# A change to a kernel

A Trainium2 kernel in Tile for eight cores. Each change is traced through the code before it is run; then its result is given, and at the end why.

## The inputs

From the reference program:

~~~python
kernel_name = 'mk_rec_standalone_d1_rec_r8_a6d737'
~~~

The reference program's inputs, by name, type and shape, before any split over the cores:

~~~text
r_x: bfloat16 [1024, 50, 300]
r_label_embedding: bfloat16 [1024, 200, 300]
L0_rec_w1: bfloat16 [300, 8]
L0_rec_b1: bfloat16 [8]
L0_rec_w2: bfloat16 [8, 1]
L0_rec_w3: bfloat16 [300, 8]
L0_rec_b3: bfloat16 [8]
L0_rec_w4: bfloat16 [8, 1]
L0_rec_w5: bfloat16 [600, 300]
L0_rec_b5: bfloat16 [300]
L0_rec_w6: bfloat16 [300, 300]
L0_rec_b6: bfloat16 [300]
L0_rec_w7: bfloat16 [44850, 300]
L0_rec_b7: bfloat16 [300]
L0_rec_w8: bfloat16 [600, 300]
L0_rec_b8: bfloat16 [300]
L0_rec_v: bfloat16 [300, 4]
~~~

## The kernel

This version passes the check below.

~~~python
import numpy as np
import ml_dtypes
import concourse.bass as bass
from concourse import mybir
from concourse.masks import make_identity
dt = mybir.dt
BF = dt.bfloat16
F32 = dt.float32
OP = mybir.AluOpType
AF = mybir.ActivationFunctionType
AX = mybir.AxisListType
S8 = ("core_a", "core_b", "hbm")
GROUPS = [list(range(8))]
E = 300
T, R = 6, 8
PAD = -4294967295.0
SPLIT = [(3, 12), (3, 12)] + [(3, 12)] * 3 + [(4, 9), (5, 6), (6, 6)]
PIECES = ((0, 3), (3, 6), (6, 8))
QC = ((0, 1), (2, 3))
def input_shard_spec():
    return {"r_x": (S8, None, None), "r_label_embedding": (S8, None, None)}
def _tables():
    blocks = []
    for jb in range(38):
        lo, hi = 1 + R * jb, min(R * jb + R, 299)
        j0 = min(lo, 292)
        for ib in range(50):
            i0 = T * ib
            if i0 >= hi:
                continue
            blocks.append((i0, j0, lo, hi))
    assert len(blocks) <= 1024
    idx = np.zeros((8, 128, 4 + T), np.int32)
    msk = np.zeros((8, 128, T, R), np.float32)
    for n in range(1024):
        c, p = n % 8, n // 8
        i0, j0, lo, hi = blocks[n] if n < len(blocks) else (0, 1, 1, 0)
        idx[c, p, 0], idx[c, p, 1], idx[c, p, 8], idx[c, p, 9] = i0, j0, E + i0, E + j0
        for a in range(T):
            i = i0 + a
            idx[c, p, 2 + a] = i * (599 - i) // 2 + j0 - i - 1
            for t in range(R):
                j = j0 + t
                if lo <= j <= hi and i < j:
                    msk[c, p, a, t] = 1.0
    assert idx.min() >= 0 and idx[:, :, 2:8].max() + R <= 44850
    return idx, msk
def kernel(tc, ins, outs):
    nc = tc.nc
    x, lab, w7 = ins["r_x"], ins["r_label_embedding"], ins["L0_rec_w7"]
    W = {k: ins["L0_rec_" + k] for k in ("w1", "b1", "w2", "w3", "b3", "w4", "w5", "b5", "w6", "b6", "b7", "w8", "b8", "v")}
    idx_np, msk_np = _tables()
    idx_d = nc.inline_tensor(idx_np, name="pair_idx")
    msk_d = nc.inline_tensor(msk_np, name="pair_msk")
    cst = np.zeros((128, 128 + 128), np.float32)
    for p in range(128):
        cst[p, (p % 16) * 8:(p % 16) * 8 + 8] = 1.0
        cst[p, 128 + (p % 8) * 16 + p // 8] = 1.0
    cst_d = nc.inline_tensor(cst.astype(ml_dtypes.bfloat16), name="sel_cst")
    bm_np = np.zeros((100, 6), np.float32)
    bm_np[:50, 0] = 1.0
    bm_np[50:, 1] = 1.0
    for k in range(2):
        for h in range(2):
            bm_np[16 * (k + 1) * h:16 * (k + 1) * (h + 1), 2 + 2 * k + h] = 1.0
    bm_d = nc.inline_tensor(bm_np, name="half_msk")
    hdr = [nc.dram_tensor(f"h_all{q}", [len(QC[q]), E, 256], BF) for q in range(2)]
    with (
        tc.sbuf_pool(name="const", bufs=1) as cp,
        tc.sbuf_pool(name="work", bufs=2) as wk,
        tc.psum_pool(name="ps", bufs=1) as pp,
    ):
        mine = [cp.tile([16, hi - lo, 200], BF, name=f"mine{lo}") for lo, hi in PIECES]
        every = [nc.dram_tensor(f"res_all{lo}", [8, hi - lo, 16, 200], BF) for lo, hi in PIECES]
        frs = [cp.tile([128, E], BF, name=f"fr{s}") for s in range(8)]
        with (
            tc.collective(
                replica_groups=GROUPS,
                shared_outs=[h[:, :, :] for h in hdr] + [f[:] for f in frs] + [e[:, :, :, :] for e in every],
                sems=11 + len(PIECES),
            ) as cc,
        ):
            _body(tc, nc, cc, cp, wk, pp, x, lab, w7, W, idx_d, msk_d, cst_d, bm_d, hdr, mine, every, frs, outs)
def _body(tc, nc, cc, cp, wk, pp, x, lab, w7, W, idx_d, msk_d, cst_d, bm_d, hdr, mine, every, frs, outs):
    V, A, G, P, SP = nc.vector, nc.scalar, nc.gpsimd, nc.tensor, nc.sync
    big = lambda nm: wk.tile([128, 25, E], BF, name=nm, tag="big", bufs=4)
    def psum(shape, dtype, nm, tag="mm", bufs=3):
        return pp.tile(shape, dtype, name=nm, tag=tag, bufs=bufs)
    xq = []
    def load_x(q, parts):
        xt = big(f"xt{q}")[0:100, 0:16, :]
        for lo, hi in parts:
            d = SP.dma_start(out=xt[:, lo:hi, :], in_=x[32 * q + 2 * lo:32 * q + 2 * hi].rearrange("(g t) n e -> (t n) g e", t=2))
        xq.append(xt)
        return d
    w13 = cp.tile([100, 2, 3, 8], BF, name="w13")
    w24 = cp.tile([128, 2, 8], BF, name="w24")
    b13 = cp.tile([64, 2, 8], BF, name="b13")
    it = cp.tile([128, 4 + T], dt.int32, name="it")
    row = lambda k: W[k].rearrange("t o -> (t o)")[None, :].to_broadcast([128, 8]) if len(W[k].shape) == 2 else W[k][None, :].to_broadcast([128, 8])
    with nc.allow_non_contiguous_dma(reason="small weights"):
        for h, a in enumerate(("w1", "w3")):
            A.dma_start(out=w13[:, h], in_=W[a][:, :].rearrange("(c p) t -> p c t", p=100))
        A.dma_start(out=w24[:, 0], in_=row("w2"))
        load_x(0, ((0, 8), (8, 16)))
        SP.dma_start(out=w24[:, 1], in_=row("w4"))
        load_x(1, ((0, 16),))
        pid = G.partition_id()
        G.dma_start(out=it[:], in_=idx_d[bass.ds(pid, 1), :, :].rearrange("a p n -> (a p) n"))
        for h in range(2):
            for k, a in enumerate((("b1", "w2"), ("b3", "w4"))[h]):
                G.dma_start(out=b13[32 * h:32 * h + 32, k], in_=row(a)[0:32])
    bm = cp.tile([100, 6], F32, name="bm")
    SP.dma_start(out=bm[:], in_=bm_d[:, :])
    w5 = cp.tile([100, 6 * E + 28], BF, name="w5")
    SP.dma_start(out=w5[:, 0:6 * E].rearrange("p (c e) -> p c e", c=6), in_=W["w5"][:, :].rearrange("(c p) e -> p c e", p=100))
    load_x(2, ((0, 16),))
    br = cp.tile([9, 100], BF, name="br")
    for k, b in enumerate(("b5", "b6", "b7")):
        SP.dma_start(out=br[3 * k:3 * k + 3, :], in_=W[b][:].rearrange("(c e) -> c e", c=3))
    load_x(3, ((0, 16),))
    mk = cp.tile([128, T, R], F32, name="mk")
    pid2 = SP.partition_id()
    SP.dma_start(out=mk[:], in_=msk_d[bass.ds(pid2, 1), :, :, :].rearrange("a p n m -> (a p) n m"))
    cs = cp.tile([128, 256], BF, name="cs")
    SP.dma_start(out=cs[:], in_=cst_d[:, :])
    b8 = cp.tile([1, E], BF, name="b8")
    SP.dma_start(out=b8[:], in_=W["b8"][:].rearrange("(o e) -> o e", o=1))
    sel = cs[:, 0:128]
    gat = cs[:, 128:256].rearrange("p (g b) -> p g b", g=8)
    w6 = cp.tile([100, 3, E], BF, name="w6")
    w8 = cp.tile([100, 6, E], BF, name="w8")
    lts = []
    st = {}
    def load_label(s_, gate):
        lt = big(f"lt{s_}")
        for lo, hi in ((0, 13), (13, 25)):
            d = SP.dma_start(out=lt[:, lo:hi, :], in_=lab[16 * s_:16 * (s_ + 1), :, :].rearrange("b (g k) u -> (b g) k u", g=8)[:, lo:hi, :])
            if lo == 0:
                tc.add_manual_dep(d.ins, gate.ins.name, mybir.DependencyInfo(mybir.DependencyClass.Sync, mybir.DependencyReason.DATA), reason="keep the DMA queues short for the exchanges")
        lts.append(lt)
    with tc.manual_schedule():
        warm = cp.tile([128, 256], BF, name="warm")
        V.memset(warm[:], 0.0)
        ones = cp.tile([1, 128], BF, name="ones")
        V.memset(ones[:], 1.0)
        ident = cp.tile([128, 128], BF, name="ident")
        make_identity(nc, ident[:])
        idf = cp.tile([100, 100], F32, name="idf")
        make_identity(nc, idf[:])
        V.memset(w5[:, 6 * E:], 0.0)
        base = cp.tile([128, E], BF, name="base")
        V.memset(base[:], 0.0)
        bTb = cp.tile([100, 3], BF, name="bTb")
        xTs = [cp.tile([100, 828], BF, name=f"xT{k}") for k in range(6)]
        for xT in xTs:
            V.memset(xT[:, 800:], 0.0)
        tl = cp.tile([1, 8], F32, name="tl")
        A.activation(tl[:], ones[0:1, 0:8], AF.Exp)
        scb = psum([128, 64, 2, 2], F32, "scb", "res", 1)
        scs = scb[:]
        pw_ = psum([128, 256], F32, "pwarm", "acc", 2)
        def busy(n):
            for _ in range(n):
                P.matmul(pw_[:], lhsT=warm[:, 0:128], rhs=warm[:, 0:256], start=True, stop=True)
        busy(18)
        def mask_ops(q):
            Q = q // 2
            nf = len(QC[Q])
            xu = xq[q].bitcast(dt.uint16)
            if q == QC[Q][0]:
                st["am", Q] = wk.tile([100, 32], F32, name="am")
                st.setdefault(("zz", Q), None)
                if st["zz", Q] is None:
                    st["zz", Q] = wk.tile([100, 2, 64], F32, name="zz")
            am, zz = st["am", Q], st["zz", Q]
            mm = wk.tile([100, 16, 284], dt.uint16, name="mm", tag="prod")
            flat = mm[:].rearrange("p g n -> p (g n)")
            m1, m2, m3, m4 = [flat[:, 16 * o:16 * (o + n)].rearrange("p (g n) -> p g n", g=16) for o, n in ((0, 150), (150, 76), (226, 38), (264, 20))]
            m1h = [lambda e, g=g: e.tensor_tensor(out=m1[:, g], in0=xu[:, g, 0:150], in1=xu[:, g, 150:300], op=OP.bitwise_or) for g in (slice(0, 8), slice(8, 16))]
            if q != 2:
                m1h[1](G)
            if q == 3:
                m1h[0](G)
            yield
            if q < 3:
                m1h[0](V)
            if q == 2:
                yield
            if q == 2:
                m1h[1](V)
                yield
            V.tensor_tensor(out=m2, in0=m1[:, :, 0:76], in1=m1[:, :, 74:150], op=OP.bitwise_or)
            yield
            V.tensor_tensor(out=m3, in0=m2[:, :, 0:38], in1=m2[:, :, 38:76], op=OP.bitwise_or)
            yield
            V.tensor_tensor(out=m4, in0=m3[:, :, 0:20], in1=m3[:, :, 18:38], op=OP.bitwise_or)
            yield
            V.tensor_scalar(m4, m4, 0x7FFF, None, op0=OP.bitwise_and)
            yield
            o = 16 * (q - QC[Q][0])
            V.tensor_reduce(out=am[:, o:o + 16], in_=m4, axis=AX.X, op=OP.max)
            yield
            if q == QC[Q][-1]:
                n = 16 * nf
                V.tensor_scalar(zz[:, 1, 0:2 * n].rearrange("p (h g) -> p h g", h=2), am[:, None, 0:n].to_broadcast([100, 2, n]), 0.0, PAD, op0=OP.is_equal, op1=OP.mult)
            yield
        def step(gen, n=1):
            for _ in range(n):
                next(gen, None)
        pbds = [cp.tile([100, 4, 144 * len(QC[q])], BF, name=f"pbd{q}") for q in range(2)]
        ms = [mask_ops(q) for q in range(4)]
        for q in range(2):
            V.memset(pbds[q][:], 0.0)
        step(ms[0], 1)
        step(ms[1], 1)
        vi = cp.tile([128, T * 4], BF, name="vi")
        vj = cp.tile([128, R * 4], BF, name="vj")
        off = lambda k: bass.IndirectOffsetOnAxis(ap=it[:, k:k + 1], axis=0)
        G.indirect_dma_start(out=vi[:], out_offset=None, in_=W["v"][:, :], in_offset=off(0))
        G.indirect_dma_start(out=vj[:], out_offset=None, in_=W["v"][:, :], in_offset=off(1))
        wt = [cp.tile([128, R, E], BF, name=f"wt{a}") for a in range(T)]
        def load_w7(a):
            st["w7", a] = G.indirect_dma_start(out=wt[a][:].rearrange("p r e -> p (r e)"), out_offset=None, in_=w7[:, :], in_offset=off(2 + a))
        for a in range(4):
            load_w7(a)
        gp = cp.tile([128, T, R, 4], F32, name="gp")
        sela = cp.tile([128, 128, 8], BF, name="sela")
        gg = cp.tile([128, T, R], F32, name="gg")
        def pair_tables():
            vj4 = vj[:].rearrange("p (r c) -> p r c", c=4)
            for a in range(T):
                G.tensor_tensor(out=gp[:, a], in0=vj4, in1=vi[:, None, a * 4:(a + 1) * 4].to_broadcast([128, R, 4]), op=OP.mult)
        def make_sela():
            st["sela"] = G.tensor_copy(sela[:], ident[:, :, None].to_broadcast([128, 128, 8]))
        def pair_g():
            V.tensor_reduce(out=gg[:], in_=gp[:], axis=AX.X, op=OP.add)
            V.tensor_tensor(out=gg[:], in0=gg[:], in1=mk[:], op=OP.mult)
        todo = {0: [], 1: [], 2: []}
        for a_ in range(T):
            for t_ in range(R):
                todo[2 if (a_, t_) in ((4, 5), (5, 1), (5, 5)) else 1 if t_ in (3, 4, 6) or (a_, t_) == (4, 1) else 0].append((a_, t_))
        def scale(eng, n):
            for _ in range(min(n, len(todo[eng]))):
                a, t = todo[eng].pop(0)
                o, sc = wt[a][:, t, :], gg[:, a, t:t + 1]
                if eng == 2:
                    G.tensor_scalar(o, o, sc, None, op0=OP.mult)
                elif eng == 1:
                    A.activation(o, o, AF.Copy, scale=sc)
                else:
                    V.tensor_scalar(o, o, sc, None, op0=OP.mult)
        wab = cp.tile([100, 3, 2, 2], BF, name="wab")
        bz = cp.tile([64, 1], F32, name="bz")
        bT = cp.tile([100, 9], F32, name="bT")
        def score_weights():
            wp = cp.tile([100, 3, 2, 8], F32, name="wp")
            ws = cp.tile([100, 3, 2], F32, name="ws")
            V.tensor_tensor(out=wp[:], in0=w13[:].rearrange("p h c t -> p c h t"), in1=w24[0:100, None].to_broadcast([100, 3, 2, 8]), op=OP.mult)
            V.tensor_reduce(out=ws[:], in_=wp[:], axis=AX.X, op=OP.add)
            V.tensor_copy(wab[:, :, :, 0], ws[:])
            V.tensor_tensor(out=wab[:, :, :, 1], in0=ws[:], in1=wab[:, :, :, 0], op=OP.subtract)
        def score_bias():
            bp = cp.tile([64, 8], F32, name="bp")
            V.tensor_tensor_reduce(out=bp[:], in0=b13[:, 0], in1=b13[:, 1], scale=1.0, scalar=0.0, op0=OP.mult, op1=OP.add, accum_out=bz[:])
        def bias_T():
            pbt = psum([100, 9], BF, "pbt")
            P.transpose(pbt[:], br[:], ident[0:9, 0:9])
            V.tensor_copy(bT[:], pbt[:])
            V.tensor_copy(bTb[:], pbt[:, 6:9])
        def tr(u, cs_=range(3)):
            q, hf = u // 2, u % 2
            for c in cs_:
                pt = psum([100, 8, 100], BF, "pt", *(("acc", 2) if c == 1 else ("tp", 2)))
                if c == 2:
                    busy(2)
                for g in range(8):
                    P.transpose(pt[:, g, :], xq[q][:, 8 * hf + g, c * 100:(c + 1) * 100], ident[0:100, 0:100])
                xT = xTs[3 * hf + c][:, 0:800].rearrange("p (g m) -> p g m", g=8)
                if c == 1 and u not in (2, 3):
                    V.tensor_copy(xT, pt[:])
                else:
                    A.copy(xT, pt[:])
        def score(u):
            for g in range(8):
                for c in range(3):
                    P.matmul(scs[:, 8 * u + g], lhsT=xTs[3 * (u % 2) + c][:, g * 100:g * 100 + 128], rhs=wab[:, c].rearrange("p h l -> p (h l)"), start=(c == 0), stop=(c == 2), skip_group_check=True)
        def zsum(Q):
            n = 16 * len(QC[Q])
            if ("zz", Q) not in st:
                st["zz", Q] = wk.tile([100, 2, 64], F32, name="zz")
            V.tensor_reduce(out=st["zz", Q][:, 0, 0:2 * n].rearrange("p (h g) -> p g h", h=2), in_=scs[0:100, 16 * QC[Q][0]:16 * QC[Q][0] + n], axis=AX.X, op=OP.add)
        def z0(Q):
            nf = len(QC[Q])
            n = 32 * nf
            zz = st["zz", Q]
            zt = psum([64, 2, 100], F32, "zt")
            for k in range(2):
                P.transpose(zt[0:n, k, :], zz[:, k, 0:n], idf[:])
            s = wk.tile([64, 100], F32, name="s")
            A.activation(s[0:n], zt[0:n, 0, :], AF.Exp, bias=bz[0:n])
            st["s", Q] = s, zt
        def z1(Q):
            n = 32 * len(QC[Q])
            s, zt = st["s", Q]
            s2 = wk.tile([64, 2, 50], F32, name="s2")
            nm = wk.tile([64, 2], F32, name="nm")
            for t in range(2):
                V.tensor_tensor_reduce(out=s2[0:n, t], in0=zt[0:n, 1, 50 * t:50 * t + 50], in1=s[0:n, 50 * t:50 * t + 50], scale=-1.0, scalar=3.0e38, op0=OP.add, op1=OP.min, accum_out=nm[0:n, t:t + 1])
            pe = wk.tile([64, 2, 50], F32, name="pe")
            sm = wk.tile([64, 2], F32, name="sm")
            for t in range(2):
                A.activation(pe[0:n, t, :], s2[0:n, t], AF.Exp, scale=-1.0, bias=nm[0:n, t:t + 1], accum_out=sm[0:n, t:t + 1])
            st["pe", Q] = pe, sm
        def z2(Q):
            n = 32 * len(QC[Q])
            pe, sm = st["pe", Q]
            rs = wk.tile([64, 2], F32, name="rs")
            V.reciprocal(rs[0:n], sm[0:n])
            pb = wk.tile([64, 2, 50], BF, name="pb")
            V.tensor_tensor(out=pb[0:n], in0=pe[0:n], in1=rs[0:n, :, None].to_broadcast([n, 2, 50]), op=OP.mult)
            st["pb", Q] = pb
        def z3(Q):
            nf = len(QC[Q])
            n = 32 * nf
            pb = st["pb", Q]
            ptr = psum([100, 64], BF, "ptr")
            P.transpose(ptr[:, 0:n], pb[0:n].rearrange("p t n -> p (t n)"), ident[0:n, 0:n])
            pv = pbds[Q][:].rearrange("p j (i x) -> p j i x", x=36)
            for t in range(2):
                V.tensor_scalar(pv[:, :, :, 2 * t:2 * t + 2], ptr[:, 0:n].rearrange("p (h j i) -> p j i h", h=2, j=4), bm[:, t:t + 1], None, op0=OP.mult)
        def pool_q(Q):
            ni = 4 * len(QC[Q])
            pq = psum([128, E], F32, "pq")
            for i in range(ni):
                for j in range(4):
                    g = ni * j + i
                    P.matmul(pq[32 * j:32 * j + 32, :], lhsT=pbds[Q][:, j, 32 * i:32 * i + 32], rhs=xq[QC[Q][g // 16]][:, g % 16, :], start=(i == 0), stop=(i == ni - 1), tile_position=(0, 32 * j), skip_group_check=True)
            qs = wk.tile([128, E], BF, name="qs")
            A.copy(qs[:], pq[:])
            st["qs", Q] = qs
        def q_tr(Q):
            nf = len(QC[Q])
            qs = st["qs", Q]
            pt = psum([100, 3, 128], BF, "qt")
            for c in range(3):
                P.transpose(pt[:, c, :], qs[:, c * 100:(c + 1) * 100], ident[:])
            qT = wk.tile([100, 2, 3, 64], BF, name="qT")
            pv = pt[:].rearrange("p c (j y h) -> p h c j y", j=4, h=2)
            for h in range(2):
                V.tensor_copy(qT[:, h, :, 0:32 * nf].rearrange("p c (j y) -> p c j y", j=4), pv[:, h, :, :, 0:8 * nf])
            st["qT", Q] = qT
        hTs = [cp.tile([100, 3, 64], BF, name=f"hT{h}") for h in range(2)]
        def dense_h(Q, mid=lambda: None):
            dense_mm(Q)
            dense_out(Q, mid)
        def dense_mm(Q):
            n = 32 * len(QC[Q])
            qT = st["qT", Q]
            ph = st["ph", Q] = psum([128, 3, 64], F32, "ph")
            for c in range(3):
                for k in range(6):
                    P.matmul(ph[:, c, 0:n], lhsT=w5[:, k * E + c * 100:k * E + c * 100 + 128], rhs=qT[:, k // 3, k % 3, 0:n], start=(k == 0), stop=(k == 5))
        def dense_out(Q, mid=lambda: None):
            nf = len(QC[Q])
            n = 32 * nf
            ph = st["ph", Q]
            hq = cp.tile([100, nf, 3, 32], BF, name=f"hq{Q}")
            V.tensor_tensor(out=hq[:].rearrange("p f c b -> p c f b"), in0=ph[0:100, :, 0:n].rearrange("p c (f b) -> p c f b", f=nf), in1=bT[:, 0:3, None, None].to_broadcast([100, 3, nf, 32]), op=OP.add)
            inc = cc.remote_dma_broadcast_einops(hdr[Q][:, :, :].rearrange("f (c p) (r b) -> f c p r b", c=3, r=8), hq[:], remote_sem=cc.sems[Q], repeat="R p f c b -> S f c p R b")
            mid()
            cc.wait_inc(cc.sems[Q], inc, acquire=[hdr[Q][:, :, :]])
            st["hq", Q] = hq
            if Q == 0:
                h_copy(Q)
        def h_copy(Q):
            nf = len(QC[Q])
            n = 32 * nf
            A.copy(hTs[Q][:, :, 0:n].rearrange("p c (f b) -> p f c b", f=nf), st["hq", Q][:])
        hab = {}
        def expand(k):
            src = hdr[k // 2][:, :, :].rearrange("f e n -> (f e) n")
            ha = cp.tile([128, T, 256], BF, name=f"ha{k}")
            hb = cp.tile([128, R, 256], BF, name=f"hb{k}")
            o = (8, 9) if k % 2 else (0, 1)
            st["ha", k] = G.indirect_dma_start(out=ha[:].rearrange("p t b -> p (t b)"), out_offset=None, in_=src, in_offset=off(o[0]))
            st["hb", k] = G.indirect_dma_start(out=hb[:].rearrange("p t b -> p (t b)"), out_offset=None, in_=src, in_offset=off(o[1]))
            hab[k] = ha, hb
        xas = {}
        def make_xa(s_, a):
            q, hf = s_ // 2, s_ % 2
            ha, hb = hab[q]
            xa = wk.tile([128, R, 128], BF, name="xa", bufs=8)
            bv = hb[:].rearrange("p t (r f b) -> p t r f b", r=8, f=2)[:, :, :, hf, :]
            av = ha[:].rearrange("p t (r f b) -> p t r f b", r=8, f=2)[:, :, :, hf, :]
            V.tensor_tensor(out=xa[:].rearrange("p t (r b) -> p t r b", r=8), in0=bv, in1=av[:, a:a + 1].to_broadcast([128, R, 8, 16]), op=OP.mult)
            xas[s_, a] = xa
        tr(0)
        score_weights()
        tr(1)
        step(ms[0], 2)
        score(0)
        tr(2)
        step(ms[0], 5)
        score(1)
        tr(3)
        step(ms[1], 2)
        score(2)
        tr(4, (0,))
        step(ms[1], 5)
        score(3)
        zsum(0)
        tr(4, (2,))
        busy(6)
        step(ms[2], 1)
        score_bias()
        z0(0)
        z1(0)
        tr(4, (1,))
        tr(5, (0,))
        z2(0)
        step(ms[2], 1)
        busy(6)
        z3(0)
        bias_T()
        step(ms[2], 1)
        tr(5, (1,))
        pool_q(0)
        step(ms[2], 2)
        score(4)
        q_tr(0)
        step(ms[2], 2)
        tr(5, (2,))
        pair_tables()
        step(ms[3], 1)
        dense_mm(0)
        dense_out(0)
        step(ms[2], 2)
        score(5)
        expand(0)
        for a in range(4, T):
            load_w7(a)
        expand(1)
        tr(6, (0, 1))
        pair_g()
        tr(6, (2,))
        scale(0, 5)
        tr(7, (0,))
        scale(1, 1)
        score(6)
        scale(0, 5)
        busy(2)
        tr(7, (1, 2))
        scale(1, 2)
        scale(0, 5)
        busy(2)
        score(7)
        scale(1, 6)
        scale(2, 3)
        busy(12)
        scale(0, 5)
        make_xa(0, 0)
        def cross_mm(s_, a):
            if a == 0:
                st["pf", s_] = psum([128, E], F32, "pf", "acc", 2)
            for t in range(R):
                st["cm", s_, a] = P.matmul(st["pf", s_][:], lhsT=xas[s_, a][:, t, :], rhs=wt[a][:, t, :], start=(a == 0 and t == 0), stop=(a == T - 1 and t == R - 1))
        def send_f(s_):
            fs = wk.tile([128, E], BF, name="fs")
            A.copy(fs[:], st["pf", s_][:])
            sem = cc.sems[3 + s_]
            inc = cc.remote_dma_broadcast_einops(frs[s_][:], fs[:], remote_sem=sem, rearrange="R (S b) e -> S (R b) e")
            cc.wait_inc(sem, inc, acquire=[frs[s_][:]])
        def base_bias():
            pbo = psum([1, E], F32, "pbo")
            for c in range(3):
                P.matmul(pbo[:], lhsT=bTb[:, c:c + 1], rhs=w8[:, 3 + c, :], start=(c == 0), stop=(c == 2))
            bo = cp.tile([1, E], BF, name="bo")
            V.tensor_tensor(out=bo[:], in0=pbo[:], in1=b8[:], op=OP.add)
            st["bo"] = bo
        def make_base(h):
            f6 = cp.tile([100, 3, 64], BF, name=f"f6{h}")
            pf6 = psum([100, 3, 64], F32, "pf6")
            for c in range(3):
                for k in range(3):
                    P.matmul(pf6[:, c, :], lhsT=w6[:, k, c * 100:(c + 1) * 100], rhs=hTs[h][:, k, :], start=(k == 0), stop=(k == 2))
            V.tensor_tensor(out=f6[:], in0=pf6[:], in1=bT[:, 3:6, None].to_broadcast([100, 3, 64]), op=OP.add)
            st["f6", h] = f6
        def make_base2(h):
            f6 = st["f6", h]
            pbt_ = psum([128, E], F32, "pbase")
            pb = pbt_[64 * h:64 * h + 64, :]
            kw = dict(tile_position=(0, 64 * h), skip_group_check=True)
            for c in range(3):
                P.matmul(pb, lhsT=f6[:, c, :], rhs=w8[:, c, :], start=(c == 0), stop=False, **kw)
            P.matmul(pb, lhsT=ones[:, 0:64], rhs=st["bo"][:], start=False, stop=True, **kw)
            A.copy(base[64 * h:64 * h + 64], pb)
        def out8_a(s_):
            pT = psum([100, 3, 128], F32, "pT")
            for c in range(3):
                P.matmul(pT[:, c, :], lhsT=frs[s_][:, c * 100:(c + 1) * 100], rhs=sel, start=True, stop=True)
            f7 = wk.tile([100, 3, 128], BF, name="f7")
            st["f7i", s_] = A.copy(f7[:], pT[:])
            st["f7", s_] = f7
        def out8_b(s_):
            f7 = st["f7", s_]
            po = psum([128, E], F32, "po")
            P.matmul(po[:], lhsT=sela[:, 16 * s_:16 * s_ + 16, :].rearrange("p b g -> p (b g)"), rhs=base[:], start=True, stop=False)
            for c in range(3):
                P.matmul(po[:], lhsT=f7[:, c, :], rhs=w8[:, 3 + c, :], start=False, stop=(c == 2))
            ob = wk.tile([128, E], BF, name="ob")
            A.copy(ob[:], po[:])
            st["ob", s_] = ob
            st["rr", s_] = wk.tile([128, 25], F32, name="rr", bufs=4)
            st["prod", s_] = wk.tile([128, 16, E], BF, name="prod", tag="prod")
        def lab_pool(s_, lo, hi):
            lt, ob, prod = lts[s_], st["ob", s_], st["prod", s_]
            NA, NP = SPLIT[s_]
            ks = list(range(NA, NA + NP, 2))
            if hi < 9:
                ks = ks[:len(ks) // 2]
            elif lo:
                ks = ks[len(ks) // 2:]
            for k in ks:
                n = min(2, NA + NP - k)
                st["lp", s_, lo] = G.tensor_tensor(out=prod[:, k:k + n, :], in0=lt[:, k:k + n, :], in1=ob[:, None, :].to_broadcast([128, n, E]), op=OP.mult)
        def lab_mul(s_):
            lt, ob, prod = lts[s_], st["ob", s_], st["prod", s_]
            NA = SPLIT[s_][0]
            V.tensor_tensor(out=prod[:, 0:NA, :], in0=lt[:, 0:NA, :], in1=ob[:, None, :].to_broadcast([128, NA, E]), op=OP.mult)
        def lab_ttr(s_, lo, hi):
            lt, ob, rr = lts[s_], st["ob", s_], st["rr", s_]
            for k in range(max(25 - hi, sum(SPLIT[s_])), 25 - lo):
                junk = wk.tile([128, E], BF, name="junk")
                V.tensor_tensor_reduce(out=junk[:], in0=lt[:, k, :], in1=ob[:], scale=1.0, scalar=0.0, op0=OP.mult, op1=OP.add, accum_out=rr[:, k:k + 1])
        def lab_acc(s_, lo, hi):
            prod, rr = st["prod", s_], st["rr", s_]
            for k in range(lo, min(hi, sum(SPLIT[s_]))):
                junk2 = wk.tile([128, E], BF, name="junk2")
                A.activation(junk2[:], prod[:, k, :], AF.Copy, accum_out=rr[:, k:k + 1])
        def fold_v(s_, lo, hi):
            lt, ob = lts[s_], st["ob", s_]
            V.tensor_tensor(out=lt[:, lo:hi, :], in0=lt[:, lo:hi, :], in1=ob[:, None, :].to_broadcast([128, hi - lo, E]), op=OP.mult)
        def fold_g(s_, lo, hi):
            lt, ob = lts[s_], st["ob", s_]
            for k in range(lo, hi, 2):
                n = min(2, hi - k)
                G.tensor_tensor(out=lt[:, k:k + n, :], in0=lt[:, k:k + n, :], in1=ob[:, None, :].to_broadcast([128, n, E]), op=OP.mult)
        def fold_p(s_, lo, hi, w=15):
            lt = lts[s_]
            pz = psum([128, hi - lo, w], F32, "pz", "tp", 2)
            for c in range(0, E, w):
                P.matmul(pz[:], lhsT=ident[:], rhs=lt[:, lo:hi, c:c + w], start=(c == 0), stop=(c + w == E))
            return pz
        def fold_r(s_, lo, hi, pz):
            with nc.allow_low_precision("rounded once, as the other results are"):
                V.tensor_reduce(out=st["rr", s_][:, lo:hi], in_=pz[:], axis=AX.X, op=OP.add)
        def fold_a(s_, lo, hi):
            lt, rr = lts[s_], st["rr", s_]
            for k in range(lo, hi):
                junk2 = wk.tile([128, E], BF, name="junk2")
                A.activation(junk2[:], lt[:, k, :], AF.Copy, accum_out=rr[:, k:k + 1])
        def fold_t(s_, lo, hi):
            lt, ob, rr = lts[s_], st["ob", s_], st["rr", s_]
            for k in range(lo, hi):
                junk = wk.tile([128, E], BF, name="junk")
                V.tensor_tensor_reduce(out=junk[:], in0=lt[:, k, :], in1=ob[:], scale=1.0, scalar=0.0, op0=OP.mult, op1=OP.add, accum_out=rr[:, k:k + 1])
        def fin_a(s_):
            rb = wk.tile([128, 25], BF, name="rb")
            V.tensor_copy(rb[:], st["rr", s_][:])
            st["rb", s_] = rb
        def fin_b(s_):
            rb = st["rb", s_]
            pres = psum([16, 200], F32, "pres", "res", 1)
            st["pres", s_] = pres
            for g in range(8):
                P.matmul(pres[:, g * 25:(g + 1) * 25], lhsT=gat[:, g, :], rhs=rb[:], start=True, stop=True)
        def fin_c(s_):
            pres = st["pres", s_]
            for i, (lo, hi) in enumerate(PIECES):
                if lo <= s_ < hi:
                    A.copy(mine[i][:, s_ - lo, :], pres[:])
                if s_ == hi - 1:
                    sem = cc.sems[11 + i]
                    inc = cc.remote_dma_broadcast_einops(every[i][:, :, :, :], mine[i][:], remote_sem=sem, repeat="R p s f -> S R s p f")
                    cc.wait_inc(sem, inc, acquire=[every[i][:, :, :, :]])
                    SP.dma_start(out=outs[0][:, :].rearrange("(r s p) k -> r s (p k)", p=16, s=8)[:, lo:hi, :], in_=every[i][:, :, :, :].rearrange("r s p k -> r s (p k)"))
        make_xa(0, 1)
        hooks = {}
        for w_, k in ((w6, "w6"), (w8, "w8")):
            d = SP.dma_start(out=w_[:], in_=W[k][:, :].rearrange("(c p) e -> p c e", p=100))
            tc.add_manual_dep(d.ins, st["ha", 0].ins.name, mybir.DependencyInfo(mybir.DependencyClass.Sync, mybir.DependencyReason.DATA), reason="behind the first exchange")
        def hook(s_, a):
            def add(fn):
                hooks[s_, a] = fn
            return add
        @hook(0, 0)
        def _():
            scale(1, 3)
            make_xa(0, 2)
            make_xa(0, 3)
        @hook(0, 1)
        def _():
            scale(0, 3)
            scale(1, 4)
            make_xa(0, 4)
        @hook(0, 2)
        def _():
            scale(0, 3)
            scale(1, 3)
            make_xa(0, 5)
            load_label(0, st["ha", 1])
        @hook(0, 3)
        def _():
            step(ms[3], 8)
            zsum(1)
        @hook(0, 4)
        def _():
            base_bias()
        @hook(0, 5)
        def _():
            z0(1)
        @hook(1, 0)
        def _():
            z1(1)
            z2(1)
            make_base(0)
        @hook(1, 1)
        def _():
            z3(1)
            make_base2(0)
        @hook(1, 2)
        def _():
            pool_q(1)
        @hook(1, 3)
        def _():
            q_tr(1)
        @hook(1, 4)
        def _():
            dense_h(1)
        @hook(2, 2)
        def _():
            h_copy(1)
        @hook(3, 0)
        def _():
            make_base(1)
        @hook(4, 0)
        def _():
            make_base2(1)
        for s_ in range(8):
            nx = s_ + 1 < 8
            for a in range(T):
                cross_mm(s_, a)
                hooks.get((s_, a), lambda: None)()
                if a == 0:
                    if s_ >= 3:
                        fin_a(s_ - 3)
                    if s_ >= 2:
                        lab_ttr(s_ - 2, 6, 25)
                        lab_acc(s_ - 2, 4, 9)
                if a == 3 and s_ >= 3:
                    fin_b(s_ - 3)
                if nx and s_ == 0:
                    if a == 4:
                        make_xa(1, 0)
                    if a == 5:
                        for k in range(1, 4):
                            make_xa(1, k)
                elif s_ == 1 and a == 0:
                    make_xa(1, 4)
                    make_xa(1, 5)
                if s_ == 3:
                    if a >= 2 and a < 5:
                        make_xa(4, 2 * a - 4)
                        make_xa(4, 2 * a - 3)
                elif nx and a < 4 and s_ > 0:
                    for k in ((0, 1), (2,), (3,), (4,))[a]:
                        make_xa(s_ + 1, k)
                if a == 2 and s_ >= 1:
                    out8_a(s_ - 1)
                    if s_ >= 2:
                        load_label(s_, st["cm", s_, 1] if s_ != 3 else st["hb", 2])
                    if s_ >= 2:
                        lab_acc(s_ - 2, 9, 11)
                if a == 3 and s_ >= 1:
                    out8_b(s_ - 1)
                    if s_ >= 2:
                        lab_acc(s_ - 2, 11, 16)
                    if nx:
                        lab_mul(s_ - 1)
                        lab_pool(s_ - 1, 0, 3)
                        lab_ttr(s_ - 1, 0, 1)
                    else:
                        fold_v(6, 0, 5)
                        fold_v(6, 5, 10)
                        fold_v(6, 10, 15)
                        fold_g(6, 19, 25)
                        fold_t(6, 15, 19)
                if a == 4 and s_ >= 3:
                    fin_c(s_ - 3)
                if a == 4 and nx and s_ > 0 and s_ != 3:
                    make_xa(s_ + 1, 5)
                if a == 4 and s_ >= 1:
                    if nx:
                        lab_ttr(s_ - 1, 1, 6)
                    else:
                        fold_a(6, 0, 2)
            send_f(s_)
            if s_ == 0:
                make_sela()
                load_label(1, st["sela"])
            else:
                if s_ in (2, 3):
                    expand(s_)
                if nx:
                    lab_acc(s_ - 1, 0, 4)
                    lab_pool(s_ - 1, 3, 9)
        fin_a(5)
        pv_ = psum([128, 256], F32, "pv_", "acc", 2)
        def busy2(n):
            for _ in range(n):
                P.matmul(pv_[:], lhsT=warm[:, 0:128], rhs=warm[:, 0:256], start=True, stop=True)
        pz = fold_p(6, 5, 10)
        pz5 = fold_p(6, 10, 15)
        fold_a(6, 2, 5)
        out8_a(7)
        pz6 = fold_p(6, 19, 23)
        busy2(1)
        out8_b(7)
        fold_r(6, 5, 10, pz)
        fold_r(6, 10, 15, pz5)
        fin_b(5)
        fin_c(5)
        fold_a(6, 23, 25)
        fold_r(6, 19, 23, pz6)
        fold_v(7, 0, 5)
        fold_g(7, 20, 25)
        busy2(4)
        fold_v(7, 5, 8)
        z0_ = fold_p(7, 0, 5)
        fin_a(6)
        fold_a(7, 5, 8)
        fold_v(7, 8, 15)
        fin_b(6)
        fold_a(7, 20, 22)
        busy2(2)
        z1_ = fold_p(7, 8, 15)
        fold_v(7, 15, 20)
        fold_r(7, 0, 5, z0_)
        z2_ = fold_p(7, 22, 25)
        fold_r(7, 8, 15, z1_)
        z3_ = fold_p(7, 15, 20)
        fold_r(7, 22, 25, z2_)
        fold_r(7, 15, 20, z3_)
        fin_c(6)
        fin_a(7)
        fin_b(7)
        fin_c(7)
~~~

## The check

Each version is built for the chip and then run in the instruction-level simulator with its race detector on. The run must end, and the outputs must be finite and agree with the reference within bounds. A version can fail by a data race, a semaphore race, a deadlock, NaN or inf, wrong values, a read of memory that it has not written, or a refusal by the build. The simulator fills memory that was never written with NaN and refuses most reads of bytes that still belong to an earlier tile. Tile gives a tile its slot at its first write; tiles of one tag take their slots in the order in which the code first writes them, while other ready work may be reordered; a deadlock over slots is found when the kernel is built.

## Change 1, to the kernel above

~~~diff
--- before.py
+++ after.py
@@ -16,7 +16,7 @@
 PAD = -4294967295.0
 SPLIT = [(3, 12), (3, 12)] + [(3, 12)] * 3 + [(4, 9), (5, 6), (6, 6)]
 PIECES = ((0, 3), (3, 6), (6, 8))
-QC = ((0, 1), (2, 3))
+QC = ((0,), (1,), (2, 3))
 def input_shard_spec():
     return {"r_x": (S8, None, None), "r_label_embedding": (S8, None, None)}
 def _tables():
@@ -64,7 +64,7 @@
         for h in range(2):
             bm_np[16 * (k + 1) * h:16 * (k + 1) * (h + 1), 2 + 2 * k + h] = 1.0
     bm_d = nc.inline_tensor(bm_np, name="half_msk")
-    hdr = [nc.dram_tensor(f"h_all{q}", [len(QC[q]), E, 256], BF) for q in range(2)]
+    hdr = [nc.dram_tensor(f"h_all{q}", [len(QC[q]), E, 256], BF) for q in range(3)]
     with (
         tc.sbuf_pool(name="const", bufs=1) as cp,
         tc.sbuf_pool(name="work", bufs=2) as wk,
@@ -165,7 +165,7 @@
                 P.matmul(pw_[:], lhsT=warm[:, 0:128], rhs=warm[:, 0:256], start=True, stop=True)
         busy(18)
         def mask_ops(q):
-            Q = q // 2
+            Q = min(q, 2)
             nf = len(QC[Q])
             xu = xq[q].bitcast(dt.uint16)
             if q == QC[Q][0]:
@@ -178,17 +178,12 @@
             flat = mm[:].rearrange("p g n -> p (g n)")
             m1, m2, m3, m4 = [flat[:, 16 * o:16 * (o + n)].rearrange("p (g n) -> p g n", g=16) for o, n in ((0, 150), (150, 76), (226, 38), (264, 20))]
             m1h = [lambda e, g=g: e.tensor_tensor(out=m1[:, g], in0=xu[:, g, 0:150], in1=xu[:, g, 150:300], op=OP.bitwise_or) for g in (slice(0, 8), slice(8, 16))]
-            if q != 2:
-                m1h[1](G)
+            m1h[1](G)
             if q == 3:
                 m1h[0](G)
             yield
             if q < 3:
                 m1h[0](V)
-            if q == 2:
-                yield
-            if q == 2:
-                m1h[1](V)
                 yield
             V.tensor_tensor(out=m2, in0=m1[:, :, 0:76], in1=m1[:, :, 74:150], op=OP.bitwise_or)
             yield
@@ -208,9 +203,9 @@
         def step(gen, n=1):
             for _ in range(n):
                 next(gen, None)
-        pbds = [cp.tile([100, 4, 144 * len(QC[q])], BF, name=f"pbd{q}") for q in range(2)]
+        pbds = [cp.tile([100, 4, 144 * len(QC[q])], BF, name=f"pbd{q}") for q in range(3)]
         ms = [mask_ops(q) for q in range(4)]
-        for q in range(2):
+        for q in range(3):
             V.memset(pbds[q][:], 0.0)
         step(ms[0], 1)
         step(ms[1], 1)
@@ -222,7 +217,7 @@
         wt = [cp.tile([128, R, E], BF, name=f"wt{a}") for a in range(T)]
         def load_w7(a):
             st["w7", a] = G.indirect_dma_start(out=wt[a][:].rearrange("p r e -> p (r e)"), out_offset=None, in_=w7[:, :], in_offset=off(2 + a))
-        for a in range(4):
+        for a in range(2):
             load_w7(a)
         gp = cp.tile([128, T, R, 4], F32, name="gp")
         sela = cp.tile([128, 128, 8], BF, name="sela")
@@ -277,7 +272,7 @@
                 for g in range(8):
                     P.transpose(pt[:, g, :], xq[q][:, 8 * hf + g, c * 100:(c + 1) * 100], ident[0:100, 0:100])
                 xT = xTs[3 * hf + c][:, 0:800].rearrange("p (g m) -> p g m", g=8)
-                if c == 1 and u not in (2, 3):
+                if c == 1 and u not in (2, 3, 6, 7):
                     V.tensor_copy(xT, pt[:])
                 else:
                     A.copy(xT, pt[:])
@@ -371,18 +366,19 @@
             mid()
             cc.wait_inc(cc.sems[Q], inc, acquire=[hdr[Q][:, :, :]])
             st["hq", Q] = hq
-            if Q == 0:
+            if Q < 2:
                 h_copy(Q)
         def h_copy(Q):
             nf = len(QC[Q])
             n = 32 * nf
-            A.copy(hTs[Q][:, :, 0:n].rearrange("p c (f b) -> p f c b", f=nf), st["hq", Q][:])
+            o = 32 * (QC[Q][0] % 2)
+            A.copy(hTs[QC[Q][0] // 2][:, :, o:o + n].rearrange("p c (f b) -> p f c b", f=nf), st["hq", Q][:])
         hab = {}
         def expand(k):
-            src = hdr[k // 2][:, :, :].rearrange("f e n -> (f e) n")
+            src = hdr[min(k, 2)][:, :, :].rearrange("f e n -> (f e) n")
             ha = cp.tile([128, T, 256], BF, name=f"ha{k}")
             hb = cp.tile([128, R, 256], BF, name=f"hb{k}")
-            o = (8, 9) if k % 2 else (0, 1)
+            o = (8, 9) if k == 3 else (0, 1)
             st["ha", k] = G.indirect_dma_start(out=ha[:].rearrange("p t b -> p (t b)"), out_offset=None, in_=src, in_offset=off(o[0]))
             st["hb", k] = G.indirect_dma_start(out=hb[:].rearrange("p t b -> p (t b)"), out_offset=None, in_=src, in_offset=off(o[1]))
             hab[k] = ha, hb
@@ -397,68 +393,69 @@
             xas[s_, a] = xa
         tr(0)
         score_weights()
+        pair_tables()
         tr(1)
         step(ms[0], 2)
         score(0)
-        tr(2)
-        step(ms[0], 5)
+        tr(2, (0, 1))
+        step(ms[0], 2)
         score(1)
-        tr(3)
-        step(ms[1], 2)
-        score(2)
-        tr(4, (0,))
-        step(ms[1], 5)
-        score(3)
+        tr(2, (2,))
+        step(ms[0], 3)
         zsum(0)
-        tr(4, (2,))
-        busy(6)
         step(ms[2], 1)
         score_bias()
         z0(0)
+        tr(3, (0,))
+        step(ms[1], 1)
         z1(0)
-        tr(4, (1,))
-        tr(5, (0,))
+        step(ms[1], 1)
+        tr(3, (1,))
         z2(0)
-        step(ms[2], 1)
-        busy(6)
+        busy(2)
+        step(ms[1], 1)
         z3(0)
         bias_T()
-        step(ms[2], 1)
-        tr(5, (1,))
+        score(2)
+        step(ms[1], 1)
         pool_q(0)
-        step(ms[2], 2)
-        score(4)
+        tr(3, (2,))
+        step(ms[1], 2)
         q_tr(0)
-        step(ms[2], 2)
-        tr(5, (2,))
-        pair_tables()
-        step(ms[3], 1)
+        score(3)
+        step(ms[1], 1)
         dense_mm(0)
         dense_out(0)
-        step(ms[2], 2)
+        load_w7(2)
+        expand(0)
+        zsum(1)
+        tr(4, (0,))
+        z0(1)
+        tr(4, (1, 2))
+        pair_g()
+        z1(1)
+        tr(5, (0,))
+        scale(0, 2)
+        z2(1)
+        scale(0, 3)
+        tr(5, (1,))
+        z3(1)
+        scale(1, 2)
+        score(4)
+        pool_q(1)
+        tr(5, (2,))
+        scale(0, 5)
+        q_tr(1)
         score(5)
-        expand(0)
-        for a in range(4, T):
+        scale(1, 1)
+        dense_mm(1)
+        dense_out(1)
+        for a in range(3, T):
             load_w7(a)
         expand(1)
-        tr(6, (0, 1))
-        pair_g()
-        tr(6, (2,))
-        scale(0, 5)
-        tr(7, (0,))
-        scale(1, 1)
-        score(6)
-        scale(0, 5)
-        busy(2)
-        tr(7, (1, 2))
-        scale(1, 2)
-        scale(0, 5)
-        busy(2)
-        score(7)
-        scale(1, 6)
-        scale(2, 3)
-        busy(12)
-        scale(0, 5)
+        scale(1, 3)
+        tr(6)
+        busy(8)
         make_xa(0, 0)
         def cross_mm(s_, a):
             if a == 0:
@@ -596,53 +593,62 @@
             return add
         @hook(0, 0)
         def _():
+            scale(0, 5)
+            scale(1, 4)
+            scale(2, 3)
+            make_xa(0, 2)
+        @hook(0, 1)
+        def _():
+            score(6)
+            scale(0, 5)
             scale(1, 3)
-            make_xa(0, 2)
             make_xa(0, 3)
-        @hook(0, 1)
+            tr(7, (0, 1))
+        @hook(0, 2)
         def _():
             scale(0, 3)
             scale(1, 4)
             make_xa(0, 4)
-        @hook(0, 2)
+            tr(7, (2,))
+            load_label(0, st["ha", 1])
+        @hook(0, 3)
         def _():
             scale(0, 3)
             scale(1, 3)
             make_xa(0, 5)
-            load_label(0, st["ha", 1])
-        @hook(0, 3)
-        def _():
-            step(ms[3], 8)
-            zsum(1)
+            score(7)
         @hook(0, 4)
         def _():
+            step(ms[2], 8)
             base_bias()
         @hook(0, 5)
         def _():
-            z0(1)
+            step(ms[3], 8)
+            zsum(2)
         @hook(1, 0)
         def _():
-            z1(1)
-            z2(1)
+            z0(2)
             make_base(0)
         @hook(1, 1)
         def _():
-            z3(1)
+            z1(2)
+            z2(2)
             make_base2(0)
         @hook(1, 2)
         def _():
-            pool_q(1)
-        @hook(1, 3)
-        def _():
-            q_tr(1)
+            z3(2)
         @hook(1, 4)
         def _():
-            dense_h(1)
-        @hook(2, 2)
-        def _():
-            h_copy(1)
+            pool_q(2)
+        @hook(1, 5)
+        def _():
+            q_tr(2)
+        @hook(2, 1)
+        def _():
+            dense_h(2)
         @hook(3, 0)
         def _():
+            h_copy(2)
             make_base(1)
         @hook(4, 0)
         def _():
~~~

### Trace

1. The diff, hunk by hunk.
 - `QC` gets three groups: (0), (1), (2,3).
 - `hdr` becomes three DRAM tensors with f = 1, 1, 2.
 - `mask_ops` uses `Q = min(q, 2)`. For q = 2 its second half moves from V to G, and the yields change.
 - `pbds` becomes three tiles. Only `load_w7(0)` and `load_w7(1)` are issued early.
 - `tr` sends c = 1 of units 6 and 7 through ScalarE.
 - `h_copy` and `expand` are re-indexed.
 - The prologue is reordered: units 0–3 feed two small exchanges, and `tr(7)` and `score(6)`, `score(7)` move into hooks.
 - The hooks are rewritten: group 2 runs at (0,4) to (2,1), and `h_copy(2)` at (3,0).

2. Semaphores. `sems=11 + len(PIECES)` gives 14. `dense_out` now uses indices 0, 1, 2, `send_f` uses `3 + s_` = 3..10, and the pieces use 11..13. No index is shared. `shared_outs` iterates over `hdr`, so the third tensor is registered.

3. The mask generator. The kept `yield` sits under `if q < 3`. For q < 3 the steps are: G half, V half, m2, m3, m4, and-mask, reduce, zz, which is eight.
 - `ms[0]` is stepped 1+2+2+3 = 8, complete before `zsum(0)`.
 - `ms[1]` is stepped 1+1+1+1+1+2+1 = 8, complete before `zsum(1)`.
 - `ms[2]` is stepped 1, then 8 at (0,4). `ms[3]` needs seven and gets 8 at (0,5), before `zsum(2)`.
 So every zz half is written before `z0` reads it.

4. Tags of the masks. `mm` shares "prod" with bufs=2. mm2 is first written after `ms[0]` has finished, so mm0's slot is free. mm3 at (0,5) follows the end of `ms[1]`. `am` and `zz` have two slots and three tiles; the third is first written at (0,4) or (0,5), long after the first one's last reader. These close.

5. Shapes for nf = 1. `pbd` is [100,4,144] and 144/36 = 4 = i. The last window is 96..128. `ptr[:, 0:32]` splits as h=2, j=4, i=4. `pool_q` has ni = 4, so g = 4j+i ≤ 15. In `q_tr`, `0:8*nf` takes 8 of 16 y, giving 32 columns. `h_copy` writes columns 0 and 32 of `hTs[0]`, and 0..64 of `hTs[1]`. All are in bounds, and the pbd and hq byte totals are unchanged.

6. `expand`: k = 0, 1, 2 use row offsets 0, 1 in their own tensor. k = 3 uses the E-shifted offsets in `hdr[2]`, which has 600 rows. Correct.

7. Scales. `todo` holds 26, 19 and 3 entries. The V calls sum to 2+3+5+5+5+3+3 = 26. The A calls sum to 2+1+3+4+3+4+3 = 20, at least 19. Before `cross_mm(0,0)` ten V and six A scales are issued, which covers a = 0 and 1. (0,0) covers a = 2, (0,1) a = 3, (0,2) a = 4 and (0,3) a = 5. Each precedes its matmul.

8. `xTs` reuse. `tr(2,…)` follows `score(0)`, `tr(3,…)` follows `score(1)`, `tr(6)` follows `score(4)`, and `tr(7,…)` follows `score(5)`; `score(7)` comes after `tr(7,(2,))`. Every score finds its own three pieces.

9. The "big" slots. lt0 needs xt0, whose last reader is `pool_q(0)`; lt1 needs xt1, released after `pool_q(1)` in the prologue; lt2 at (2,2) needs xt2, whose `pool_q(2)` is at (1,4). This closes.

10. Is the bias right in groups of one chunk? `zsum` lays the columns out as "(h g)" with g = 16 for Q = 0 and 1, so rows 0–15 are h = 0 and rows 16–31 are h = 1. `z0` uses `bias=bz[0:n]` with n = 32, but `b13[32 * h:32 * h + 32, k]` puts the h = 1 bias at rows 32–63. Rows 16–31 therefore get b1·w2 instead of b3·w4. The unused `bm` columns 2..5 mark 16-row halves, yet nothing reads them. The values are wrong wherever the two biases differ; whether they do is not shown.

11. PSUM tags: "mm" 3, "acc" 2, "tp" 2, "res" 1, which makes the eight banks that the Trainium skill gives per partition. "acc" is shared by `pw_`, the c = 1 `pt` tiles, `pf` and, at the end, `pv_`.
 - `pw_` is first written by `busy(18)`, and every `busy` writes it again. `tr` itself contains `if c == 2: busy(2)`.
 - In the old code the last `busy(12)` and all of `tr(7)` came before `cross_mm(0,0)`, so `pw_` was finished when `pf` of s = 0 was written.

12. The new order on TensorE is `tr(6)`, `busy(8)`, `cross_mm(0,0)`, hook (0,0), `cross_mm(0,1)`, hook (0,1) with `tr(7, (0, 1))`, `cross_mm(0,2)`, hook (0,2) with `tr(7, (2,))`.
 - `cross_mm(0,0)` gives pf0 the second acc slot. pf0 is held until `A.copy(fs[:], st["pf", s_][:])` in `send_f(0)`, after `cross_mm(0,5)`.
 - `pw_` holds the first acc slot. Its last access is the `busy(2)` inside `tr(7, (2,))`.
 - In between, c = 1 of `tr(7, (0, 1))` asks for a third acc tile.

13. Can that `pt` get a slot? Releasing `pw_` needs `busy(2)`, which follows the transposes on TensorE. Releasing pf0 needs `cross_mm(0,2)` to `(0,5)`, also behind them. If TensorE keeps the written order, as `tc.manual_schedule()` indicates, the transposes wait for a release that stands behind them. Could the builder hoist the ready `busy(2)` over the blocked transposes? That would break the cycle, but inside a manual schedule this is unlikely; `c == 2` also comes in a later hook.

14. The "mm" tag, briefly: `zt` is last read in `z1`, and `pq`, `qt` and `ph` each by their own copy. Group 2's `zt` lives from (1,0) to (1,1) next to `pf6`, so three slots suffice.

15. Weighing. The slot cycle on "acc" among `pw_`, pf0 and the c = 1 tile of `tr(7)` is met while the build allocates slots, before anything runs. The shifted bias of step 10 would come second, as wrong values. The forecast is a deadlock found at build.

Verdict before the run: it deadlocks (chance of passing: 5 in 100).

### Result

The version deadlocked.

~~~text
concourse.bass_interp.DeadlockException: Deadlock detected!
Tile pt_940 (needed by I-941, InstMatmult from kernel.py::273) is waiting for a slot of tag 'acc' of pool 'ps' (bufs=2); all of that tag's slots are held by pf_865, pwarm_194.
If the tiles on a line above must be live at the same time, raise bufs= for their tag or give some of them another tag.
Core 0, ins I-942, InstMatmult from kernel.py::273 deadlocked waiting for instruction I-941, InstMatmult from kernel.py::273 to start in instruction I-942
Core 0, ins I-943, InstMatmult from kernel.py::273 deadlocked waiting for instruction I-942, InstMatmult from kernel.py::273 to start in instruction I-943
Core 0, ins I-945, InstMatmult from kernel.py::273 deadlocked waiting for instruction I-944, InstMatmult from kernels/tile_own_0
~~~

## Trying a fix

Steps 12 and 13 found it: pt_940 is the c = 1 tile of `tr(7, (0, 1))`, pwarm_194 is `pw_`, pf_865 is pf0, on 'acc' with bufs=2. I-941 to I-943 are its transposes. Step 10's bias rows, a separate fault behind it, are mended too.

~~~diff
--- before.py
+++ after.py
@@ -96,5 +96,5 @@
     w13 = cp.tile([100, 2, 3, 8], BF, name="w13")
     w24 = cp.tile([128, 2, 8], BF, name="w24")
-    b13 = cp.tile([64, 2, 8], BF, name="b13")
+    b13 = cp.tile([64, 2, 2, 8], BF, name="b13")
     it = cp.tile([128, 4 + T], dt.int32, name="it")
     row = lambda k: W[k].rearrange("t o -> (t o)")[None, :].to_broadcast([128, 8]) if len(W[k].shape) == 2 else W[k][None, :].to_broadcast([128, 8])
@@ -110,5 +110,6 @@
         for h in range(2):
             for k, a in enumerate((("b1", "w2"), ("b3", "w4"))[h]):
-                G.dma_start(out=b13[32 * h:32 * h + 32, k], in_=row(a)[0:32])
+                for v, m in enumerate((16, 32)):
+                    G.dma_start(out=b13[m * h:m * h + m, v, k], in_=row(a)[0:m])
     bm = cp.tile([100, 6], F32, name="bm")
     SP.dma_start(out=bm[:], in_=bm_d[:, :])
@@ -247,5 +248,5 @@
                     V.tensor_scalar(o, o, sc, None, op0=OP.mult)
         wab = cp.tile([100, 3, 2, 2], BF, name="wab")
-        bz = cp.tile([64, 1], F32, name="bz")
+        bz = cp.tile([64, 2], F32, name="bz")
         bT = cp.tile([100, 9], F32, name="bT")
         def score_weights():
@@ -258,5 +259,6 @@
         def score_bias():
             bp = cp.tile([64, 8], F32, name="bp")
-            V.tensor_tensor_reduce(out=bp[:], in0=b13[:, 0], in1=b13[:, 1], scale=1.0, scalar=0.0, op0=OP.mult, op1=OP.add, accum_out=bz[:])
+            for v, n in enumerate((32, 64)):
+                V.tensor_tensor_reduce(out=bp[0:n], in0=b13[0:n, v, 0], in1=b13[0:n, v, 1], scale=1.0, scalar=0.0, op0=OP.mult, op1=OP.add, accum_out=bz[0:n, v:v + 1])
         def bias_T():
             pbt = psum([100, 9], BF, "pbt")
@@ -267,5 +269,5 @@
             q, hf = u // 2, u % 2
             for c in cs_:
-                pt = psum([100, 8, 100], BF, "pt", *(("acc", 2) if c == 1 else ("tp", 2)))
+                pt = psum([100, 8, 100], BF, "pt", *(("acc", 2) if c == 1 and u < 7 else ("tp", 2)))
                 if c == 2:
                     busy(2)
@@ -294,5 +296,5 @@
                 P.transpose(zt[0:n, k, :], zz[:, k, 0:n], idf[:])
             s = wk.tile([64, 100], F32, name="s")
-            A.activation(s[0:n], zt[0:n, 0, :], AF.Exp, bias=bz[0:n])
+            A.activation(s[0:n], zt[0:n, 0, :], AF.Exp, bias=bz[0:n, Q // 2:Q // 2 + 1])
             st["s", Q] = s, zt
         def z1(Q):
~~~

Unit 7's c = 1 tile now rotates through "tp", whose tiles are freed by ScalarE copies, so TensorE reaches the last `busy(2)` and `pw_` is free before pf of s = 1. PSUM stays at eight banks. Groups 0 and 1 read bias column 0, split at row 16; group 2 reads column 1, split at row 32. The new risks are four more small DMAs, under 100 bytes of SBUF, and an ordering fault in the reordered prologue that the deadlock hid. A pass is likelier. Chance of passing: 80 in 100.

The patched version was refused by the build.

~~~text
(TensorTensor: I-226)Source Kernel "test_kernel:timed_kernel"File "kernel.py",line 181 [ERROR] [NCC_EBIR039] Integer operation bitwise_or with dtype uint16 not supported on Pool engine - This operation/dtype combination is not supported on Pool engine. Bitwise ops (and, or, xor, not) are only supported on DVE for 32-bit integers. abs_value_int is a unary op and not valid for TensorTensor.
~~~

### A second try, on top of the first

The deadlock over 'acc' is no longer reported; the run shows a different fault, which the first report did not name. The build refuses I-226, a TensorTensor with bitwise_or on uint16 on the Pool engine. Line 181 of the patched file is the `m1h` list, whose lambda issues `e.tensor_tensor(..., op=OP.bitwise_or)` on `xu`, the uint16 view of x. With `m1h[1](G)` the engine is GpSimd. I-226 is likely the call for q = 0, which stood in the kernel before the change; the change added the same call for q = 2, and `m1h[0](G)` for q = 3 is of the same kind. Why the earlier kernel was not refused is not shown. A repair has to keep every bitwise_or off Pool. VectorE already does the other half and all of m2 to m4 in this dtype.

~~~diff
--- before.py
+++ after.py
@@ -180,7 +180,7 @@
             m1, m2, m3, m4 = [flat[:, 16 * o:16 * (o + n)].rearrange("p (g n) -> p g n", g=16) for o, n in ((0, 150), (150, 76), (226, 38), (264, 20))]
             m1h = [lambda e, g=g: e.tensor_tensor(out=m1[:, g], in0=xu[:, g, 0:150], in1=xu[:, g, 150:300], op=OP.bitwise_or) for g in (slice(0, 8), slice(8, 16))]
-            m1h[1](G)
+            m1h[1](V)
             if q == 3:
-                m1h[0](G)
+                m1h[0](V)
             yield
             if q < 3:
~~~

No bitwise operation is left on Pool, and the yields and step counts are unchanged, so every mask is still complete before its reader. VectorE's inputs both start at partition 0, and its new waits are only for loads of x, which depend on none of its work. The remaining risks are a refusal of uint16 on VectorE as well, since the message speaks of 32-bit integers, or a later fault not yet reached. Chance of passing: 66 in 100.

The patched version passed the check.

The run passes with every bitwise_or on VectorE and `pt` of unit 7 on "tp"; it was not run on a chip. The patch cures both reported faults, but takes every bitwise half off Pool: those that the earlier kernel had there and q = 2's move alike. "VectorE already does the other half" fails for q = 3, where Pool had both. The bias lines were not tested alone. By the code, limiting `busy(2)` in `tr` to the units before 7 would also end the slot cycle; that was not run.

## Why change 1 failed

The message's own rule decides: a tile needs a free slot of its tag. Before the change all of `tr(7)` and `busy(12)` preceded `cross_mm(0,0)`, so the warm-up tile was finished before the accumulator was written. The second rule is the build's: Pool takes no bitwise operation on uint16. Nothing shown explains why that did not stop the earlier kernel, whose `m1h[1](G)` ran for q = 0 too.

On a chip. The build stops while the instructions are being ordered, so no program exists and nothing reaches a chip.

The trace in hindsight. The forecast of a deadlock was right, and steps 11 to 13 decided it. Step 13 guessed that hoisting `busy(2)` "is unlikely"; the warm-up tile is still listed as a holder, so it was not hoisted.

Step 15 expected wrong values to come second. The refusal of the Pool operation came first. Step 1 saw the half of q = 2 move to G without asking whether Pool takes the operation.

Step 10 has a false aside: "`bm` columns 2..5 mark 16-row halves". By `16 * (k + 1) * h` only columns 2 and 3 do; columns 4 and 5 mark 32-row halves. Its main finding stands in the code: with n = 32, `bz[0:n]` takes only the h = 0 bias. The patched version mends it, but no run shows whether the old rows would have failed. Step 14 has a small slip too: `ph` is last read by the bias add in `dense_out`, not by a copy; its conclusion does not depend on that.

To carry over. When work that takes a tile of a shared tag moves past the first write of a long-lived tile of that tag, list the live tiles of the tag at that point, including a warm-up tile that a helper such as `busy` writes again later. If they fill its slots, check that the release of the one whose slot the next tile takes does not depend on an instruction that stands behind the next tile's first write on the same engine. When an operation moves to another engine, check that the engine takes it in that dtype.
